# A change to a kernel

A Trainium2 kernel in raw Bass. Each change is traced through the code before it is run; then its result is given, and at the end why.

## The inputs

From the reference program:

~~~python
kernel_name = 'mk_decoder_postln_d1_seqx_r4_4f60dd'
~~~

The reference program's inputs, by name, type and shape:

~~~text
x: float32 [4, 512, 256]
ctx_1024: float32 [4, 512, 256]
L0_attn_q_w: float32 [256, 256]
L0_attn_k_w: float32 [256, 256]
L0_attn_v_w: float32 [256, 256]
L0_attn_b_w: float32 [4, 256]
L0_attn_convq_w: float32 [256, 4]
L0_attn_convk_w: float32 [256, 4]
L0_attn_convv_w: float32 [256, 4]
L0_attn_fir_s: float32 [4, 64, 3]
L0_attn_fir_l: float32 [4, 64, 31]
L0_attn_fir_wd: float32 [4, 64, 64]
L0_attn_g1_w: float32 [512, 316]
L0_attn_g1_b: float32 [512]
L0_attn_g2_w: float32 [20, 512]
L0_attn_g2_b: float32 [20]
L0_attn_value_bias: float32 [4]
L0_attn_log_temp: float32 [4]
L0_attn_floor_logit: float32 [4]
L0_attn_onorm_w: float32 [64]
L0_attn_o_w: float32 [256, 256]
L0_xattn_Wq: float32 [256, 256]
L0_xattn_bq: float32 [256]
L0_xattn_Wk: float32 [256, 256]
L0_xattn_bk: float32 [256]
L0_xattn_Wv: float32 [256, 256]
L0_xattn_bv: float32 [256]
L0_xattn_Wo: float32 [256, 256]
L0_xattn_bo: float32 [256]
L0_ffn_w_gate: int32 [768, 256]
L0_ffn_w_up: int32 [768, 256]
L0_ffn_w_down: int32 [256, 768]
~~~

## The kernel

This version passes the check below. Parts that the changes do not touch are left out, as marked.

~~~python
from contextlib import ExitStack
import numpy as np
import concourse.bass as bass
from concourse import mybir
F32 = mybir.dt.float32
I32 = mybir.dt.int32
F32R = mybir.dt.float32r
ALU = mybir.AluOpType
ACT = mybir.ActivationFunctionType
AX = mybir.AxisListType
P = 128
B, L, D = 4, 512, 256
H, DK = 4, 64
KT = D // P
TT = L // P
BT = B * TT
NJ = L // DK
CONV_K, FIR_S, FIR_L, FIR_W = 4, 3, 31, 64
LEVELS = 6
GH = 2 * D
NG = 5
HID = 768
MF = HID // P
XH, XD = 16, 16
TOPK = 6
PIECE = 8
NPIECE = D // PIECE
TOEP_BUFS = 4
HALF = L // 2
# ... lines 30 to 35 stand in the diff
    c["ident"] = np.eye(P)
    row, col = i[:, None] % DK, i[None, :] % DK
    c["above"] = (row < col)
    c["mask_upper"] = (i[None, :] >= i[:, None])
    c["level0"] = -((row % 2 == 1) & (col == row - 1)).astype(float)
    c["ident2"] = (row == col)
    c["blocks"] = (i[:, None] // DK == i[None, :] // DK)
    lev = np.zeros((P, LEVELS - 1, DK // 2))
    for k in range(1, LEVELS):
        even = i[:DK][(i[:DK] >> k) % 2 == 0]
        lev[:, k - 1, :] = ((row >> k) % 2 == 1) & ((row >> (k + 1)) == (even[None, :] >> (k + 1)))
    c["levels"] = lev.reshape(P, -1)
    heads = np.zeros((P, KT, COLS + 12))
    for m in range(KT):
        heads[i, m, 12 + 2 * m + i // DK] = 1.0
    c["heads"] = heads
    sel = np.zeros((4, B, NJ, 2, 4, B, NJ // 2))
    for par in range(2):
        sel[:, :, par::2, par] = np.eye(4 * B * (NJ // 2)).reshape(4, B, NJ // 2, 4, B, NJ // 2)
    c["select"] = sel
    t = np.arange(HALF)
    f = np.arange(P)
    dft, inv = np.zeros((HALF, 4, P)), np.zeros((P, 4, HALF))
    for par in range(2):
        w = 2 * np.pi * ((2 * f + par)[None, :] * t[:, None] % L) / L
        dft[:, 2 * par], dft[:, 2 * par + 1] = np.cos(w), -np.sin(w)
        inv[:, 2 * par], inv[:, 2 * par + 1] = 2 * np.cos(w).T / L, -2 * np.sin(w).T / L
    dft[:, 1, 0] = (-1.0) ** t
    inv[0, 0], inv[0, 1] = 1.0 / L, (-1.0) ** t / L
    c["dft"] = dft.reshape(2, P, 4 * P).transpose(1, 0, 2).reshape(P, -1)
    c["idft"] = inv.reshape(P, -1)
    z = np.ones((P, 2, XH)); z[0, 0] = 0.0
    c["not_dc"] = z.reshape(P, -1)
    c["is_dc"] = (1.0 - z).reshape(P, -1)
    row = np.zeros((P, P)); row[0, 0] = L
    c["dc_row"] = row
    return {n: np.ascontiguousarray(a.astype(np.float32).reshape(P, -1)) for n, a in c.items()}
LATE_CONST = ("dft", "idft", "not_dc", "is_dc", "dc_row")
class Signal:
    def __init__(self, sem, per_round, base=0):
        self.sem, self.n, self.base = sem, per_round, base
    def at(self, rnd, k):
        return rnd * self.n + (self.base + k)
    def two_before(self, rnd):
        return rnd * self.n + (self.base - self.n)
def carve(arena, sizes, at=0):
    out = {}
    for name, shape in sizes.items():
        n = int(np.prod(shape))
        v = arena[:, at:at + n]
        if len(shape) == 2:
            v = v.rearrange("p (a b) -> p a b", a=shape[0])
        elif len(shape) == 3:
            v = v.rearrange("p (a b c) -> p a b c", a=shape[0], b=shape[1])
        elif len(shape) == 4:
            v = v.rearrange("p (a b c d) -> p a b c d", a=shape[0], b=shape[1], c=shape[2])
        out[name] = v
        at += n
    assert at <= arena.shape[1], (at, arena.shape)
# ... lines 95 to 115 left out
def layer(nc, dr, out):
    ctx = ExitStack()
    with ctx:
        def sb(name, shape, dt=F32):
            return ctx.enter_context(nc.sbuf_tensor(name, shape, dt))
        def signals(stage, names, free, pair=False):
            return {n: Signal(nc.alloc_semaphore(name=f"{n}_{stage}"), k, (k * pair + 1) if n in free else 0)
                    for n, k in names.items()}
        def give_back(*of):
            nc.clear_and_free_semaphores([x.sem for sig in of for x in sig])
        banks = ctx.enter_context(nc.psum_tensor("bank", [P, 8, 512], F32))
        bank = [banks[:, i, :] for i in range(8)]
        def next_at():
            return (nc.sbuf_base + 31) // 32 * 32
        def rounded(name, width, at):
            return nc.alloc_sbuf_tensor_at(name, [P, width], F32R, offset=at)[:, :]
        first_ctx_in = Signal(ctx.enter_context(nc.semaphore("first_ctx_in")), 0)
        first_ceo = Signal(ctx.enter_context(nc.semaphore("first_ceo")), 0)
        v_win_at = next_at()
        v_win = sb("v_win", [P, 2, BT, D])
        short = sb("short", [P, BT, D])
        delta = sb("delta", [P, BT, D])
        arena_at = next_at()
        arena = sb("arena", [P, 30624])
        const_shapes = {n: a.shape[1] for n, a in shape_constants().items() if n not in LATE_CONST}
        const = {n: sb("c_" + n, [P, w]) for n, w in const_shapes.items()}
        ident = const["ident"]
        levels = const["levels"][:, :].rearrange("p (k c) -> p k c", k=LEVELS - 1)
        late = carve(v_win[:, :, :, :].rearrange("p two t c -> p (two t c)"), {
            "dft": (2, 4 * P), "idft": (4, HALF), "xq_w": (KT, D), "xkv_w": (KT, 2 * D), "xo_w": (KT, D),
            "ffn_int": (2, KT * HID)})
        FFN_INT = 2 * 4 * P + 4 * HALF + KT * D + KT * 2 * D + KT * D
        late.update(carve(arena, {"not_dc": (2, XH), "is_dc": (2, XH), "dc_row": (1, P)}, at=30416))
        dft, idft, xq_w, xkv_w, xo_w = (late[n] for n in ("dft", "idft", "xq_w", "xkv_w", "xo_w"))
        not_dc, is_dc, dc_row = (late[n] for n in ("not_dc", "is_dc", "dc_row"))
        qkv_at = next_at()
        qkv_w = sb("qkv_w", [P, KT, 3 * D])
        ffn = [late["ffn_int"][:, 0, :], late["ffn_int"][:, 1, :], qkv_w[:, :, :].rearrange("p k n -> p (k n)")]
        first_ctx, ceo_0 = ffn[2][:, 2 * D:6 * D].rearrange("p (t c) -> p t c", t=TT), ffn[2][:, 0:4 * D]
        ffn_w = [rounded("w_gate", KT * HID, v_win_at + 4 * FFN_INT), rounded("w_up", KT * HID, v_win_at + 4 * (FFN_INT + KT * HID)),
                 rounded("w_down", KT * HID, qkv_at)]
        wg, wu = (w.rearrange("p (k n) -> p k n", k=KT) for w in ffn_w[0:2])
        wd = ffn_w[2].rearrange("p (k n) -> p k n", k=MF)
        stats = sb("stats", [P, BT, NG, 3, H])
        unused = sb("unused", [P, 2, DK])
        def stat_of(b, n, s):
            return stats[:, bass.ds(b * TT, TT), n, s, :]
        ffn_in = Signal(ctx.enter_context(nc.semaphore("ffn_in")), 0)
        ffn_ready = Signal(ctx.enter_context(nc.semaphore("ffn_ready")), 0)
        beta_w = sb("beta_w", [P, KT, COLS])
        conv_w = sb("conv_w", [P, 6, CONV_K])
        short_w = sb("short_w", [P, KT, FIR_S])
        g1x_w = carve(arena, {"g1x_w": (KT, GH)}, at=B * NJ * D)["g1x_w"]
        g1s_w = sb("g1s_w", [P, GH])
        g1_bias = sb("g1_bias", [P, GH // P])
        g2_w = sb("g2_w", [P, GH // P, COLS])
        onorm = sb("onorm", [P, 1])
        ow_w = sb("ow_w", [P, KT, D])
        xq_b = sb("xq_b", [P, D])
        xkv_b = sb("xkv_b", [P, 2 * D])
        xo_b = sb("xo_b", [P, D])
        g2_bias = sb("g2_bias", [P, NG * H])
        gate_par = sb("gate_par", [P, 3, H])
        inv_temp = sb("inv_temp", [P, H])
        inv_temp5 = sb("inv_temp5", [P, H, NG])
        floor = sb("floor", [P, H])
# ... lines 182 to 187 stand in the diff
        loaded = Signal(ctx.enter_context(nc.semaphore("loaded")), 0)
        ready = Signal(ctx.enter_context(nc.semaphore("ready")), 0)
        scratch = sb("scratch", [P, 1])[:]
        n_loads = [0]
        WL = B * NJ * D
        filtered = arena[:, 0:WL].rearrange("p (f t c) -> p f t c", f=2, c=D)
        SHORT, DELTA, PLAIN, WIDE, LONG = range(NG)
        TOEP = 2 * DK * PIECE
        toep = [arena[:, WL + i * TOEP:WL + (i + 1) * TOEP].rearrange("p (f c) -> p f c", c=PIECE) for i in range(TOEP_BUFS)]
        A2 = carve(arena, {
            "xT": (KT, L), "kq": (2, 4, L), "k_tok": (2, TT, D), "v_sc": (TT, D),
            "above": (TT, 2, KT, DK), "cross": (TT, 2, KT, DK), "atT": (TT, 2, KT, P), "X": (TT, 2, KT, DK),
            "XT": (TT, 2, P), "Z": (2, 2, 4, DK // 2), "full": (TT, 2, KT, P),
            "S": (2, KT, P), "ss": (32,), "ks": (16,), "C": (16,), "root": (TT, H), "rn": (2, 2 * TT, H), "th": (16,),
            "v_piece": (2, PIECE, B * NJ), "fir_s": (4, DK)},
            at=WL + TOEP_BUFS * TOEP)
        s2 = signals(2, {
            "xT_in": 16, "proj": 4, "tap_last": 4, "conv": 12, "silu": 4, "squares": 2, "beta_mm": 1, "beta_rows": 1, "beta_rows_out": 1, "ssq_mm": 1, "q_rows": 1, "q_rows_out": 1,
            "k_turned": 2, "k_out": 2, "beta_th": 1, "beta_out": 1, "ss_eps": 1, "norms": 2, "c_steps": 5,
            "k_scaled": 2, "k_back": 2, "kT_out": 2, "gram": 2, "cross_out": 2,
            "attn_mm": 2, "attn_out": 4, "v_scaled": 1, "z_mm": 10, "z_out": 10, "w_mm": 10, "x_out": 24,
            "x_turned": 10, "xt_out": 12, "end_mm": 6, "full_out": 6, "ks_mm": 3, "r_out": 3,
            "u_mm": 4, "u_out": 4, "s_mm": 3, "s_out": 3, "o_mm": 4, "o_out": 4, "squared": 0, "job_red": 0, "rows_sq": 0, "rows_red": 0, "corner": 0,
            "v_copied": 1, "fir_mm": 1, "windows_out": 1, "turn_mm": 1, "fir_out": 1}, ())
        toep_in = [ctx.enter_context(nc.semaphore(f"toep_in{i}")) for i in range(TOEP_BUFS)]
        heads = const["heads"][:, :].rearrange("p (m c) -> p m c", m=KT)
        by_token = lambda x: x.rearrange("p (t c) -> p t c", t=TT)
        def load_keys_xT(sp, b):
            sp.dma_start(A2["xT"], dr["xT"][b].rearrange("(k p) t -> p k t", p=P)).then_inc(s2["xT_in"].sem, 16)
        def load_toep(sp, piece):
            i = piece % TOEP_BUFS
            for f in range(2):
                src = dr[("toep_w", "toep_l")[f]][piece]
                src = bass.AP(src.tensor, src.offset, [[PIECE, P], [1, DK * PIECE]])
                sp.dma_start(toep[i][:, f * DK:(f + 1) * DK, :].rearrange("p f c -> p (f c)"), src).then_inc(toep_in[i], 16)
        at1 = WL + TOEP_BUFS * TOEP + KT * L
        A1 = [carve(arena, {"xT": (KT, L), "acc": (KT, L), "sh": (KT, L), "v_sq": (KT, L), "sh_sq": (KT, L), "rows": (P,)},
                    at=at1 + u * 5248) for u in range(2)]
        vT = [carve(arena, {"vT": (KT, DK + L)}, at=at1 + 2 * 5248 + b * KT * (DK + L))["vT"] for b in range(B)]
        s1 = signals(1, {
            "xT_in0": 16, "xT_in1": 16, "proj": 2, "tap_last": 2, "conv": 6, "silu": 2, "v_turned": 4, "sh_turned": 2,
            "v_out": 4, "sh_out": 2, "sh_conv": 6, "v_squared": 2, "sh_squared": 2, "sums": 1, "rows_out": 1, "rows_turned": 1,
            "sums_out": 1, "pads": 0}, ())
        def tap_one(nc, acc, src, m, j):
            return nc.vector.scalar_tensor_tensor(out=acc[:, j:L], in0=src[:, 0:L - j],
                                                  scalar=conv_w[:, m, CONV_K - 1 - j:CONV_K - j], in1=acc[:, j:L],
                                                  op0=ALU.mult, op1=ALU.add)
        v_bank, sums_bank = (lambda n: bank[n % 3]), bank[3]
        first_kq, key_bank = A2["kq"][:, 0, :, :], (lambda m: bank[m % 3])
        with nc.Block() as block:
            @block.sync
            def _(sp):
                def load_xT(b):
                    sp.dma_start(A1[b % 2]["xT"], dr["xT"][b].rearrange("(k p) t -> p k t", p=P))\
                        .then_inc(s1[f"xT_in{b % 2}"].sem, 16)
                def load(dst, src):
# ... lines 244 to 257 stand in the diff
                load(beta_w[:, :, 0:H], dr["b_wT"].rearrange("(k p) n -> p k n", p=P))
                load(g2_w[:, :, 0:NG * H], dr["g2_wT"].rearrange("(k p) n -> p k n", p=P))
                load(onorm[0:DK, :], dr["onorm"].rearrange("(p a) -> p a", a=1))
                load(onorm[DK:P, :], dr["onorm"].rearrange("(p a) -> p a", a=1))
                load(ow_w[:], dr["o_wT"].rearrange("(k p) n -> p k n", p=P))
                load(xq_b[0:1, :], dr["xq_b"].rearrange("(a n) -> a n", a=1))
                load(xkv_b[0:1, :], dr["xkv_b"].rearrange("(a n) -> a n", a=1))
# ... lines 265 to 273 stand in the diff
            @block.tensor
            def _(pe):
                turned_bank = lambda w: bank[4 + w % 2]
                def project(n):
                    b, m = n // KT, n % KT
                    if m == 0:
                        pe.wait_ge(s1[f"xT_in{b % 2}"].sem, s1[f"xT_in{b % 2}"].at(b // 2, 16))
                    if n >= 3:
                        pe.wait_ge(s1["conv"].sem, 3 * (n - 2))
                    for k in range(KT):
                        i = nc.tensor.matmul(v_bank(n)[:], qkv_w[:, k, (m + 4) * P:(m + 5) * P], A1[b % 2]["xT"][:, k, :],
                                             start=(k == 0), stop=(k == KT - 1))
                    i.then_inc(s1["proj"].sem, 1)
                def turn_v(b):
                    pe.wait_ge(s1["silu"].sem, s1["silu"].at(b, 2))
                    for w in range(4):
                        if b or w >= 2:
                            pe.wait_ge(s1["v_out"].sem, 4 * b + w - 1)
                        for j in range(2):
                            for k in range(KT):
                                c = (2 * w + j) * DK
                                i = nc.tensor.transpose(turned_bank(w)[:, j * D + k * P:j * D + (k + 1) * P],
                                                        vT[b][:, k, c:c + P], ident[:])
                        i.then_inc(s1["v_turned"].sem, 1)
                def turn_short(b):
                    pe.wait_ge(s1["sh_conv"].sem, s1["sh_conv"].at(b, 6))
                    for i2 in range(2):
                        if b:
                            pe.wait_ge(s1["sh_out"].sem, s1["sh_out"].at(b - 1, i2 + 1))
                        for t in range(2):
                            for k in range(KT):
                                i = nc.tensor.transpose(bank[6 + i2][:, t * D + k * P:t * D + (k + 1) * P],
                                                        A1[b % 2]["sh"][:, k, (2 * i2 + t) * P:(2 * i2 + t + 1) * P], ident[:])
                        i.then_inc(s1["sh_turned"].sem, 1)
                def head_sums(b):
                    if b == 0:
                        pe.wait_ge(loaded.sem, 16 * n_loads[0])
                    pe.wait_ge(s1["v_squared"].sem, s1["v_squared"].at(b, 2))
                    pe.wait_ge(s1["sh_squared"].sem, s1["sh_squared"].at(b, 2))
                    if b:
                        pe.wait_ge(s1["sums_out"].sem, s1["sums_out"].at(b - 1, 1))
                    a1 = A1[b % 2]
                    rows = (a1["sh"], a1["sh_sq"], vT[b][:, :, DK:], a1["v_sq"])
                    for j in range(4):
                        for m in range(KT):
                            for t in range(TT):
                                i = nc.tensor.matmul(sums_bank[COLS * t:COLS * (t + 1), 0:P], heads[:, m, 12 - 4 * j:12 - 4 * j + COLS],
                                                     rows[j][:, m, t * P:(t + 1) * P], start=(j == 0 and m == 0),
                                                     stop=(j == 3 and m == KT - 1))
                    i.then_inc(s1["sums"].sem, 1)
                def turn_sums(b):
                    pe.wait_ge(s1["rows_out"].sem, s1["rows_out"].at(b, 1))
                    nc.tensor.transpose(sums_bank[:, P:2 * P], A1[b % 2]["rows"], ident[:]).then_inc(s1["rows_turned"].sem, 1)
# ... lines 327 to 332 stand in the diff
                    for k in range(KT):
# ... lines 334 to 343 stand in the diff
                project(6)
                turn_short(0)
                head_sums(0)
                turn_short(1)
                project(7)
                turn_sums(0)
                head_sums(1)
                turn_v(2)
                turn_sums(1)
                project_keys(0)
                project_keys(1)
                turn_v(3)
                project_keys(2)
                turn_short(2)
                turn_short(3)
                project_keys(3)
# ... lines 360 to 366 stand in the diff
                        if b >= 2:
                            act.wait_ge(s1["silu"].sem, s1["silu"].at(b - 2, 2))
                        a(A1[b % 2]["acc"][:, m, :], v_bank(KT * b + m)[:], ACT.Copy, scale=conv_w[:, m + 4, CONV_K - 1:CONV_K])\
                            .then_inc(s1["tap_last"].sem, 1)
                def silus(b):
                    for m in range(KT):
                        act.wait_ge(s1["conv"].sem, s1["conv"].at(b, 3 * m + 3))
                        a(vT[b][:, m, DK:], A1[b % 2]["acc"][:, m, :], ACT.Silu).then_inc(s1["silu"].sem, 1)
                def v_squares(b):
                    for m in range(KT):
                        act.wait_ge(s1["silu"].sem, s1["silu"].at(b, m + 1))
                        a(A1[b % 2]["v_sq"][:, m, :], vT[b][:, m, DK:], ACT.Square).then_inc(s1["v_squared"].sem, 1)
                def short_squares(b):
                    for m in range(KT):
                        act.wait_ge(s1["sh_conv"].sem, s1["sh_conv"].at(b, 3 * m + 3))
                        a(A1[b % 2]["sh_sq"][:, m, :], A1[b % 2]["sh"][:, m, :], ACT.Square).then_inc(s1["sh_squared"].sem, 1)
                def v_out(b):
                    for w in range(4):
                        act.wait_ge(s1["v_turned"].sem, s1["v_turned"].at(b, w + 1))
                        nc.scalar.copy(v_win[:, :, b * TT + w, :],
                                       bank[4 + w % 2][:].rearrange("p (t c) -> p t c", t=2)).then_inc(s1["v_out"].sem, 1)
                def short_out(b):
                    for i2 in range(2):
                        act.wait_ge(s1["sh_turned"].sem, s1["sh_turned"].at(b, i2 + 1))
                        nc.scalar.copy(short[:, b * TT + 2 * i2:b * TT + 2 * i2 + 2, :],
                                       bank[6 + i2][:].rearrange("p (t c) -> p t c", t=2)).then_inc(s1["sh_out"].sem, 1)
                def rows_out(b):
                    act.wait_ge(s1["sums"].sem, s1["sums"].at(b, 1))
                    nc.scalar.copy(A1[b % 2]["rows"], sums_bank[:, 0:P]).then_inc(s1["rows_out"].sem, 1)
                def sums_out(b):
                    act.wait_ge(s1["rows_turned"].sem, s1["rows_turned"].at(b, 1))
                    nc.scalar.copy(stats[:, b * TT:(b + 1) * TT, SHORT:PLAIN + 1:2, 0:2, :].rearrange("p t n s h -> p t n (s h)"),
                                   by_token(sums_bank[:, P:2 * P])[:, :, 0:16].rearrange("p t (n c) -> p t n c", n=2))\
                        .then_inc(s1["sums_out"].sem, 1)
                def key_tap_last(m):
                    act.wait_ge(s2["proj"].sem, m + 1)
                    if m == 0:
                        act.wait_ge(s1["silu"].sem, s1["silu"].at(2, 2))
                    a(first_kq[:, m, :], key_bank(m)[:], ACT.Copy, scale=conv_w[:, m, CONV_K - 1:CONV_K]).then_inc(s2["tap_last"].sem, 1)
                def key_silu(m):
                    act.wait_ge(s2["conv"].sem, 3 * m + 3)
                    a(first_kq[:, m, :], first_kq[:, m, :], ACT.Silu).then_inc(s2["silu"].sem, 1)
                taps_last(0)
                taps_last(1)
                silus(0)
                v_out(0)
                silus(1)
                taps_last(2)
                v_out(1)
                v_squares(0)
                short_squares(0)
                short_out(0)
                v_squares(1)
                taps_last(3)
                rows_out(0)
                short_squares(1)
                sums_out(0)
                short_out(1)
                silus(2)
                silus(3)
                v_out(2)
                rows_out(1)
                key_tap_last(0)
                sums_out(1)
                key_tap_last(1)
                v_out(3)
                key_tap_last(2)
                short_out(2)
                key_silu(0)
                short_out(3)
                key_tap_last(3)
                key_silu(1)
                key_silu(2)
                key_silu(3)
# ... lines 441 to 447 stand in the diff
                        for j in range(1, CONV_K):
                            if j == 1:
                                dve.wait_ge(s1["tap_last"].sem, s1["tap_last"].at(b, m + 1))
                            else:
                                dve.wait_ge(s1["conv"].sem, s1["conv"].at(b, 3 * m + j - 1))
                            tap_one(nc, A1[b % 2]["acc"][:, m, :], v_bank(KT * b + m), m + 4, j).then_inc(s1["conv"].sem, 1)
                def short_conv(b):
                    dve.wait_ge(s1["silu"].sem, s1["silu"].at(b, 2))
                    if b >= 2:
                        dve.wait_ge(s1["sums"].sem, s1["sums"].at(b - 2, 1))
                    for k in range(KT):
                        for j in range(FIR_S):
                            src = vT[b][:, k, DK - j:DK - j + L]
                            w = short_w[:, k, FIR_S - 1 - j:FIR_S - j]
                            if j == 0:
                                v.tensor_scalar(A1[b % 2]["sh"][:, k, :], src, w, None, ALU.mult).then_inc(s1["sh_conv"].sem, 1)
                                continue
                            dve.wait_ge(s1["sh_conv"].sem, s1["sh_conv"].at(b, FIR_S * k + j))
                            v.scalar_tensor_tensor(out=A1[b % 2]["sh"][:, k, :], in0=src, scalar=w, in1=A1[b % 2]["sh"][:, k, :],
                                                   op0=ALU.mult, op1=ALU.add).then_inc(s1["sh_conv"].sem, 1)
# ... lines 468 to 473 stand in the diff
                    for j in range(1, CONV_K):
                        if j == 1:
                            dve.wait_ge(s2["tap_last"].sem, m + 1)
                        else:
                            dve.wait_ge(s2["conv"].sem, 3 * m + j - 1)
                        tap_one(nc, first_kq[:, m, :], key_bank(m), m, j).then_inc(s2["conv"].sem, 1)
            @block.gpsimd
            def _(pool):
                g = nc.gpsimd
                for b in range(B):
                    g.memset(vT[b][:, 0, 0:DK], 0.0).then_inc(s1["pads"].sem, 1)
                    g.memset(vT[b][:, 1, 0:DK], 0.0).then_inc(s1["pads"].sem, 1)
                g.memset(beta_w[:], 0.0).then_inc(s1["pads"].sem, 1)
                g.memset(g2_w[:], 0.0).then_inc(s1["pads"].sem, 1)
                g.memset(g1s_w[:], 0.0).then_inc(s1["pads"].sem, 1)
                g.memset(xq_b[:], 0.0).then_inc(s1["pads"].sem, 1)
                g.memset(xkv_b[:], 0.0).then_inc(s1["pads"].sem, 1)
                g.memset(half_exp[:, 0, :], -0.5).then_inc(s1["pads"].sem, 1)
                g.memset(half_exp[:, 1, :], 0.5).then_inc(s1["pads"].sem, 1)
        A3 = []
        for u in range(2):
            a3 = carve(arena, {
                "xT": (KT, L), "statT": (L,),
                "hdnT": (GH // P, L), "lgr": (P,), "lg": (TT, H, NG), "mx": (TT, H), "w": (TT, H, NG),
                "sq_b": (1024,), "x": (TT, D), "pv": (TT, D), "ps": (TT, D), "pd": (TT, D), "onT": (KT, L), "ssh": (TT * H,),
                "rh": (TT * H,), "ln": (TT, 6), "mv": (TT, 2), "ve": (TT,), "rs": (TT,), "nm": (TT,)}, at=B * NJ * D + KT * GH + u * 10600)
            a3["pwl"] = a3["hdnT"].rearrange("p k c -> p (k c)").rearrange("p (f t c) -> p f t c", t=TT, f=2)
            a3["on"], a3["xr"] = a3["pv"], a3["ps"]
            A3.append(a3)
        s3 = signals(3, {
            "xT3_in0": 16, "xT3_in1": 16, "x3_in0": 16, "x3_in1": 16, "last_sq": 0, "last_red": 0, "small": 0, "roots": 0, "st_zero": 0,
            "last_root": 0, "st_turned": 1, "st_out": 1, "hdn_mm": 4, "gelu": 4, "lg_mm": 1, "lg_rows": 1, "lg_rows_out": 1,
            "lg_pre": 4, "lg_exp": 1, "lg_post": 5, "p_wl": 3, "p_v": 1, "p_sd": 3, "o_sum": 3, "mix_sq": 2, "mix_ss": 4,
            "r_head": 2, "o_turned": 2, "o_norm": 2, "oT_out": 2, "y_mm": 2, "res": 2, "ln_st": 9, "ln_rs": 1, "nm_out": 1,
            "x1_out": 4}, ())
        def load_turned_rows(sp, b):
            sp.dma_start(A3[b % 2]["xT"], dr["xT"][b].rearrange("(k p) t -> p k t", p=P)).then_inc(s3[f"xT3_in{b % 2}"].sem, 16)
        def load_rows(sp, b):
            sp.dma_start(A3[b % 2]["x"], dr["x"][b].rearrange("(t p) d -> p t d", p=P)).then_inc(s3[f"x3_in{b % 2}"].sem, 16)
        hid_bank = lambda b, m: bank[2 + m % 2] if b else bank[m]
        flat_z = A2["Z"].rearrange("p h a n c -> p (h a n c)")
        A2["R"], A2["U"] = flat_z[:, 0:D], flat_z[:, D:2 * D]
        A2["sq"] = A2["XT"].rearrange("p t e c -> p (t e c)").rearrange("p (k c) -> p k c", k=KT)
        k_sq = A2["above"].rearrange("p t e k c -> p (t e k c)")
        kq_of = lambda b: A2["kq"][:, b % 2, :, :]
        kT_of, qT_of = (lambda b: kq_of(b)[:, 0:KT, :]), (lambda b: kq_of(b)[:, KT:2 * KT, :])
        tok_of = lambda b: A2["k_tok"][:, b % 2, :, :]
        norms_of = lambda b, a: A2["rn"][:, b % 2, a * TT:(a + 1) * TT, :]
        OPENING = 8
        FIRST_OF, LAST_LEVELS = (8, 14, 20, 29, NPIECE), range(25, 29)
        pieces_of = lambda b: range(FIRST_OF[b], LAST_LEVELS[0] if b == B - 2 else FIRST_OF[b + 1])
        fir_bank = lambda n: bank[4 + n % 2 if n < OPENING else 3]
        tok_bank = lambda n: bank[2 + n % 2 if n < OPENING else 3]
        FROM_ROWS = [(SHORT, 2), (PLAIN, 2), (SHORT, 3), (PLAIN, 3)]
        JOBS = [(WIDE, 0), (LONG, 0), (DELTA, 0), (WIDE, 1), (DELTA, 1), (LONG, 1),
                (DELTA, 2), (WIDE, 2), (LONG, 2), (WIDE, 3), (LONG, 3)]
        KS_BANK, S_BANK, O_BANK = 2, 4, 5
        zw_first = (4, 0)
# ... lines 532 to 539 left out
        ident_half = lambda a: ident[half(a), half(a)]
        def branch(n, b):
# ... lines 542 to 544 left out
            return src.rearrange("p t (h c) -> p t h c", h=H)
# ... lines 546 to 551 left out
        def squares_of(j):
# ... lines 553 to 558 left out
            return x.rearrange("p (t h c) -> p t h c", t=TT, h=H) if JOBS[j][0] == DELTA else x.rearrange("p (t c) -> p t c", c=DK)
        def rows_squared(j):
            return delta[:, j * TT:(j + 1) * TT, :].rearrange("p t (h c) -> p t h c", h=H)
# ... lines 562 to 566 left out
        with nc.Block() as block:
            @block.sync
            def _(sp):
# ... lines 570 to 579 left out
                for b in range(B):
# ... lines 581 to 583 left out
                    if b == B - 1:
                        sp.wait_ge(s2["proj"].sem, s2["proj"].at(B - 1, 4))
                        sp.dma_start(first_ctx, dr["ctx"][0].rearrange("(t p) d -> p t d", p=P)).then_inc(first_ctx_in.sem, 16)
# ... lines 587 to 591 left out
                sp.dma_start(g1x_w, dr["g1x_wT"].rearrange("(k p) n -> p k n", p=P)).then_inc(g1x_in.sem, 16)
# ... lines 593 to 595 left out
                for n in ("dft", "idft"):
                    sp.dma_start(late[n].rearrange("p k f -> p (k f)"), dr["c_" + n]).then_inc(late_loaded.sem, 16)
                for n in ("xq_w", "xkv_w", "xo_w"):
                    sp.dma_start(late[n], dr[n + "T"].rearrange("(k p) n -> p k n", p=P)).then_inc(late_loaded.sem, 16)
            @block.tensor
            def _(pe):
# ... lines 602 to 606 left out
                def project(b, m):
# ... lines 608 to 613 left out
                    for k in range(KT):
                        i = mm(proj_bank(m)[:], qkv_w[:, k, m * P:(m + 1) * P], A2["xT"][:, k, :],
                               start=(k == 0), stop=(k == KT - 1))
                    i.then_inc(s2["proj"].sem, 1)
# ... lines 618 to 624 left out
                def turn_beta(b):
                    pe.wait_ge(s2["beta_rows_out"].sem, s2["beta_rows_out"].at(b, 1))
                    nc.tensor.transpose(bank[KS_BANK][:, P:2 * P], A2["R"][:, 0:P], ident[:]).then_inc(s2["beta_mm"].sem, 1)
# ... lines 628 to 654 left out
                def turn_k(b):
# ... lines 656 to 658 left out
                    for i2 in range(2):
                        for t in range(2):
                            for k in range(KT):
                                i = nc.tensor.transpose(turn_bank(i2)[:, t * D + k * P:t * D + (k + 1) * P],
                                                        kT_of(b)[:, k, (2 * i2 + t) * P:(2 * i2 + t + 1) * P], ident[:])
# ... lines 664 to 672 left out
                def turn_norms(b):
                    pe.wait_ge(s2["q_rows_out"].sem, s2["q_rows_out"].at(b, 1))
                    nc.tensor.transpose(turn_bank(0)[:, P:2 * P], A2["R"][:, P:2 * P], ident[:]).then_inc(s2["ssq_mm"].sem, 1)
                def turn_back(b, i2):
# ... lines 677 to 679 left out
                    for k in range(KT):
                        for t in range(2):
                            i = nc.tensor.transpose(bank[i2][:, (2 * k + t) * P:(2 * k + t + 1) * P],
                                                    tok_of(b)[:, 2 * i2 + t, k * P:(k + 1) * P], ident[:])
# ... lines 684 to 737 left out
                def turn_x(b, k, th):
# ... lines 739 to 744 left out
                    for t2 in range(2):
                        for e in range(2):
                            c = (2 * t2 + e) * P
                            i = nc.tensor.transpose(turn_bank(th)[:, c:c + P],
                                                    A2["X"][:, 2 * th + t2, e, :, :].rearrange("p k c -> p (k c)"), ident[:])
# ... lines 750 to 817 left out
                def updates(b, t, more):
# ... lines 819 to 827 left out
                    for h in range(H):
# ... lines 829 to 838 left out
                def outputs(b, t):
# ... lines 840 to 850 left out
                    for h in range(H):
                        for c in (0, DK):
                            i = mm(bank[O_BANK][c:c + DK, col + h * DK:col + (h + 1) * DK],
                                   A2["atT"][:, t, h % 2, h // 2, c:c + DK], A2["U"][:, h * DK:(h + 1) * DK],
                                   start=(t == 0 and h == 0), stop=(h == H - 1), skip_group_check=True)
# ... lines 856 to 932 left out
            def _(act):
                a = nc.scalar.activation
                def square(j):
# ... lines 936 to 938 left out
                    else:
                        act.wait_ge(s2["fir_out"].sem, (k + 1) * (NPIECE // H))
# ... lines 941 to 950 left out
                def tap_last(b, m):
                    act.wait_ge(s2["proj"].sem, s2["proj"].at(b, m + 1))
                    a(kq_of(b)[:, m, :], proj_bank(m)[:], ACT.Copy, scale=conv_w[:, m, CONV_K - 1:CONV_K])\
                        .then_inc(s2["tap_last"].sem, 1)
                def silu(b, m):
                    act.wait_ge(s2["conv"].sem, s2["conv"].at(b, 3 * m + 3))
                    a(kq_of(b)[:, m, :], kq_of(b)[:, m, :], ACT.Silu).then_inc(s2["silu"].sem, 1)
# ... lines 958 to 971 left out
                def beta_tanh(b):
                    act.wait_ge(s2["beta_mm"].sem, s2["beta_mm"].at(b, 1))
                    a(A2["th"].rearrange("p (t h) -> p t h", t=TT), by_token(bank[KS_BANK][:, P:2 * P])[:, :, 0:H], ACT.Tanh, scale=0.5).then_inc(s2["beta_th"].sem, 1)
                def gate_constants():
                    act.wait_ge(loaded.sem, 16 * n_loads[0])
                    a(inv_temp[:], gate_par[:, 1, :], ACT.Exp, scale=-1.0).then_inc(ready.sem, 1)
# ... lines 978 to 1085 left out
            def _(dve):
# ... lines 1087 to 1117 left out
                def q_sums(b):
                    dve.wait_ge(s2["ssq_mm"].sem, s2["ssq_mm"].at(b, 1))
                    v.tensor_scalar(A2["ss"][:, 0:16].rearrange("p (t h) -> p t h", t=TT), by_token(turn_bank(0)[:, P:2 * P])[:, :, 0:H], 1e-6, None,
                                    ALU.add).then_inc(s2["ss_eps"].sem, 1)
                def k_scale(b, i2):
                    dve.wait_ge(s2["norms"].sem, s2["norms"].at(b, 1))
                    kk = tok_of(b)[:, 2 * i2:2 * i2 + 2, :].rearrange("p t (h c) -> p (t h) c", h=H)
# ... lines 1125 to 1157 left out
                def job_rows(j):
# ... lines 1159 to 1161 left out
                    else:
                        dve.wait_ge(s2["fir_out"].sem, (k + 1) * (NPIECE // H))
# ... lines 1164 to 1218 left out
                def output_out(b, t):
# ... lines 1220 to 1226 left out
                    v.tensor_tensor(delta[:, b * TT + t, :].rearrange("p (h c) -> p h c", h=H),
                                    bank[O_BANK][:, col:col + D].rearrange("p (h c) -> p h c", h=H),
# ... lines 1229 to 1295 left out
            def _(pool):
# ... lines 1297 to 1303 left out
                def k_root(b):
                    pool.wait_ge(s2["c_steps"].sem, s2["c_steps"].at(b, 5))
                    g.tensor_tensor(A2["root"].rearrange("p t h -> p (t h)"), A2["C"], half_exp[:, 1, :], ALU.pow)\
                        .then_inc(s2["norms"].sem, 1)
                def q_roots(b):
# ... lines 1309 to 1312 left out
                    g.tensor_tensor(A2["rn"][:, b % 2, :, :].rearrange("p a h -> p (a h)"), A2["ss"],
                                    half_exp[:, :, :].rearrange("p a n -> p (a n)"), ALU.pow).then_inc(s2["norms"].sem, 1)
                def v_scale(b):
# ... lines 1316 to 1318 left out
                    g.tensor_tensor(A2["v_sc"].rearrange("p t (h c) -> p t h c", h=H),
                                    v_win[:, 1, bass.ds(b * TT, TT), :].rearrange("p t (h c) -> p t h c", h=H),
# ... lines 1321 to 1366 left out
        A4 = carve(arena, {"xeo": (2, TT * D), "ctx": (2, TT * D), "ceo": (2, TT * D)})
# ... lines 1368 to 1379 left out
        ctx_of = lambda b: A4["ctx"][:, b % 2, :].rearrange("p (t c) -> p t c", t=TT)
# ... lines 1381 to 1402 left out
        for u, (at, sg_at, h_at, xr_at, y_at, ln_at) in enumerate(((2048, 4608, 9216, 10240, 0, 5632),
                                                                  (6144, 11264, 12288, 17920, 24424, 25448))):
# ... lines 1405 to 1433 left out
        with nc.Block() as block:
            @block.sync
            def _(sp):
                def load_ctx(b):
                    if b >= 3:
                        sp.wait_ge(s4["ceo"].sem, s4["ceo"].at(b - 3, 2))
                    sp.dma_start(ctx_of(b), dr["ctx"][b].rearrange("(t p) d -> p t d", p=P))\
# ... lines 1441 to 1444 left out
                for n in ("not_dc", "is_dc", "dc_row"):
                    sp.dma_start(late[n].rearrange("p k f -> p (k f)"), dr["c_" + n]).then_inc(dc_loaded.sem, 16)
# ... lines 1447 to 1456 left out
                for w, (n, k) in zip(ffn, (("w_gateT", KT), ("w_upT", KT), ("w_downT", MF))):
                    if n == "w_downT":
                        sp.wait_ge(s4["spec_mm"].sem, spectrum(0, "c", 1) + 1)
                    sp.dma_start(w.bitcast(I32).rearrange("p (k n) -> p k n", k=k),
                                 dr[n].rearrange("(k p) n -> p k n", p=P)).then_inc(ffn_in.sem, 16)
# ... lines 1462 to 1468 left out
            def _(pe):
                mm = nc.tensor.matmul
                def statistics(b):
# ... lines 1472 to 1477 left out
                    for t in range(TT):
                        i = nc.tensor.transpose(bank[ST_BANK][0:60, t * P:(t + 1) * P],
                                                of_batch(b)[:, t, :, :, :].rearrange("p r s h -> p (r s h)"), ident[:])
# ... lines 1481 to 1504 left out
                def turn_logits(b):
                    pe.wait_ge(s3["lg_rows_out"].sem, s3["lg_rows_out"].at(b, 1))
                    nc.tensor.transpose(bank[LG_BANK][:, P:2 * P], A3[b % 2]["lgr"], ident[:]).then_inc(s3["lg_mm"].sem, 1)
                def turn_o(b):
# ... lines 1509 to 1511 left out
                    for k in range(KT):
                        for t in range(TT):
                            i = nc.tensor.transpose(turn3_bank(b, k)[:, t * P:(t + 1) * P], A3[b % 2]["on"][:, t, k * P:(k + 1) * P],
                                                    ident[:])
# ... lines 1516 to 1576 left out
                def turn_delays(p):
# ... lines 1578 to 1580 left out
                    for k in range(4):
                        i = mm(bank[TURN4_BANK][:, k * PW:(k + 1) * PW], A4["aeo"][rows_of(p), k * P:(k + 1) * P],
                               ident[rows_of(p), rows_of(p)], start=True, stop=True)
# ... lines 1584 to 1619 left out
                def turn(b):
# ... lines 1621 to 1627 left out
                    for k in range(KT):
                        for t in range(TT):
                            i = nc.tensor.transpose(x2_bank(b, k)[:, t * P:(t + 1) * P], short[:, b * TT + t, k * P:(k + 1) * P], ident[:])
# ... lines 1631 to 1738 left out
            def _(act):
# ... lines 1740 to 1827 left out
                a(A3[0]["sq_b"].rearrange("p (t h c) -> p t h c", t=TT, h=H), branch(DELTA, B - 1), ACT.Square).then_inc(s3["last_sq"].sem, 1)
# ... lines 1829 to 1893 left out
                for n, (b, m) in enumerate(steps):
# ... lines 1895 to 1898 left out
                    nc.scalar.activation(A5[u]["sg"][:, m % 2, :], gate_bank(n)[:], ACT.Silu, scale=1.0 / 127.0)\
# ... lines 1900 to 1909 left out
            def _(dve):
                v = nc.vector
                def gate_factors():
                    dve.wait_ge(loaded.sem, 16 * n_loads[0])
                    dve.wait_ge(ready.sem, 2)
                    v.tensor_copy(inv_temp5[:], over_last(inv_temp[:], NG)).then_inc(ready.sem, 1)
# ... lines 1916 to 1925 left out
                def last_delta():
# ... lines 1927 to 1930 left out
                    v.tensor_reduce(late_of(1), A3[0]["sq_b"].rearrange("p (t h c) -> p t h c", t=TT, h=H), AX.X, ALU.add)\
# ... lines 1932 to 1937 left out
                def softmax_before(b):
# ... lines 1939 to 1941 left out
                    v.tensor_tensor(flat(lg), by_token(bank[LG_BANK][:, P:2 * P])[:, :, 0:NG * H],
# ... lines 1943 to 1965 left out
                by_head = lambda x: x.rearrange("p t (h c) -> p t h c", h=H)
# ... lines 1967 to 2004 left out
                def head_norm(b):
                    u = b % 2
                    for i2 in range(2):
                        dve.wait_ge(s3["r_head"].sem, s3["r_head"].at(b, i2 + 1))
                        v.tensor_tensor(A3[u]["on"][:, 2 * i2:2 * i2 + 2, :].rearrange("p t (h c) -> p (t h) c", h=H),
# ... lines 2010 to 2267 left out
            def _(pool):
                g = nc.gpsimd
                give_back(s2.values())
                half_up = half_exp[:, 1, :].rearrange("p (t h) -> p t h", t=TT)
                def head_roots(b):
                    u = b % 2
                    for i2 in range(2):
                        part = slice(i2 * 8, i2 * 8 + 8)
                        pool.wait_ge(s3["mix_ss"].sem, s3["mix_ss"].at(b, 2 * i2 + 2))
                        g.tensor_tensor(A3[u]["rh"][:, part], A3[u]["ssh"][:, part], half_exp[:, 0, part], ALU.pow)\
                            .then_inc(s3["r_head"].sem, 1)
                def norm_roots(b):
                    u = b % 2
                    pool.wait_ge(s3["ln_st"].sem, s3["ln_st"].at(b, 9))
                    g.tensor_tensor(A3[u]["rs"], A3[u]["ve"], half_exp[:, 0, 0:TT], ALU.pow).then_inc(s3["ln_rs"].sem, 1)
# ... lines 2283 to 2292 left out
                def root(b):
                    pool.wait_ge(s4["ln_st"].sem, s4["ln_st"].at(b, 9))
                    g.tensor_tensor(A4["rs"][:, b, :], A4["ve"][:, b, :], half_exp[:, 0, 0:TT], ALU.pow).then_inc(s4["ln_rs"].sem, 1)
# ... lines 2296 to 2318 left out
                for b in range(B):
                    u = b % 2
                    pool.wait_ge(s5["ln_st"].sem, s5["ln_st"].at(b, 9))
                    nc.gpsimd.tensor_tensor(A5[u]["rs"], A5[u]["ve"], half_exp[:, 0, 0:TT], ALU.pow)\
                        .then_inc(s5["ln_rs"].sem, 1)
def kernel(**inputs):
# ... lines 2325 to 2337 left out
    arrays = {
        "x": a["x"], "xT": np.ascontiguousarray(a["x"].transpose(0, 2, 1)), "ctx": a["ctx_1024"],
        "qkv_wT": np.concatenate([turned(f"L0_attn_{n}_w") for n in "kqv"], axis=1),
        "b_wT": turned("L0_attn_b_w"),
        "conv_w": np.concatenate([a[f"L0_attn_conv{n}_w"] for n in "kqv"], axis=0),
# ... lines 2343 to 2357 left out
    dr = {n: nc.dram_tensor("in_" + n, v.shape, mybir.dt.from_np(v.dtype), kind="ExternalInput").ap()
          for n, v in arrays.items()}
    out = nc.dram_tensor("out_0", (B, L, D), F32, kind="ExternalOutput").ap()
    layer(nc, dr, out)
    r = _run(nc, [{"in_" + n: v for n, v in arrays.items()}], core_ids=[0])
    return r.results[0]["out_0"]
~~~

## The check

Each version is built for the chip and then run in the instruction-level simulator with its race detector on. The run must end, and the outputs must be finite and agree with the reference within bounds. A version can fail by a data race, a semaphore race, a deadlock, NaN or inf, wrong values, a read of memory that it has not written, or a refusal by the build. The simulator fills memory that was never written with NaN and refuses most reads of bytes that still belong to an earlier tile.

## Change 1, to the kernel above

~~~diff
--- before.py
+++ after.py
@@ -30,6 +30,7 @@
 BIG = 3.0e38
 COLS = 32
 PADS = 15
+WARM = 64
 def shape_constants():
     i = np.arange(P)
     c = {}
@@ -182,6 +183,8 @@
         keep = sb("keep", [P, H])
         half_exp = sb("half_exp", [P, 2, 16])
         first_loaded = Signal(ctx.enter_context(nc.semaphore("first_loaded")), 0)
+        v_w_in = Signal(ctx.enter_context(nc.semaphore("v_w_in")), 0)
+        taps_in = Signal(ctx.enter_context(nc.semaphore("taps_in")), 0)
         dc_loaded = Signal(ctx.enter_context(nc.semaphore("dc_loaded")), 0)
         late_loaded = Signal(ctx.enter_context(nc.semaphore("late_loaded")), 0)
         g1x_in = Signal(ctx.enter_context(nc.semaphore("g1x_in")), 0)
@@ -244,14 +247,16 @@
                     sp.dma_start(dst, src).then_inc(loaded.sem, 16)
                     n_loads[0] += 1
                 load_xT(0)
-                sp.dma_start(qkv_w[:], dr["qkv_wT"].rearrange("(k p) n -> p k n", p=P)).then_inc(first_loaded.sem, 16)
-                sp.dma_start(conv_w[:], dr["conv_w"].rearrange("(m p) j -> p m j", p=P)).then_inc(first_loaded.sem, 16)
+                sp.dma_start(conv_w[:], dr["conv_w"].rearrange("(m p) j -> p m j", p=P)).then_inc(taps_in.sem, 16)
+                load_xT(1)
+                sp.dma_start(ident[:], dr["c_ident"]).then_inc(first_loaded.sem, 16)
                 sp.dma_start(short_w[:], dr["fir_s"].rearrange("(k p) j -> p k j", p=P)).then_inc(first_loaded.sem, 16)
-                sp.dma_start(ident[:], dr["c_ident"]).then_inc(first_loaded.sem, 16)
-                load_xT(1)
                 for n in const:
                     if n != "ident":
                         load(const[n][:], dr["c_" + n])
+                sp.wait_ge(s1["proj"].sem, s1["proj"].at(0, 2))
+                load_xT(2)
+                sp.dma_start(qkv_w[:, :, 0:2 * D], dr["qkv_wT"].rearrange("(k p) n -> p k n", p=P)[:, :, 0:2 * D]).then_inc(first_loaded.sem, 16)
                 sp.wait_ge(s1["pads"].sem, PADS)
                 load(g1s_w[0:60, :], dr["g1s_wT"])
                 load(g1_bias[:], dr["g1_b"])
@@ -265,9 +270,8 @@
                 load(xo_b[:], dr["xo_b"].partition_broadcast(P))
                 load(g2_bias[:], dr["g2_b"].partition_broadcast(P))
                 load(gate_par[:, :, :].rearrange("p a h -> p (a h)"), dr["gate_par"].partition_broadcast(P))
-                for b in range(2, B):
-                    sp.wait_ge(s1["proj"].sem, s1["proj"].at(b - 2, 2))
-                    load_xT(b)
+                sp.wait_ge(s1["proj"].sem, s1["proj"].at(1, 2))
+                load_xT(3)
                 load_keys_xT(sp, 0)
                 for n in range(TOEP_BUFS):
                     load_toep(sp, n)
@@ -327,6 +331,7 @@
                 def project_keys(m):
                     if m == 0:
                         pe.wait_ge(s2["xT_in"].sem, 16)
+                        pe.wait_ge(first_loaded.sem, 16 * 3)
                         pe.wait_ge(s1["conv"].sem, s1["conv"].at(B - 1, 6))
                     elif m == 3:
                         pe.wait_ge(s2["conv"].sem, 3)
@@ -334,10 +339,14 @@
                         i = nc.tensor.matmul(key_bank(m)[:], qkv_w[:, k, m * P:(m + 1) * P], A2["xT"][:, k, :],
                                              start=(k == 0), stop=(k == KT - 1))
                     i.then_inc(s2["proj"].sem, 1)
-                pe.wait_ge(first_loaded.sem, 16 * 4)
-                pe.wait_ge(s1["pads"].sem, PADS)
+                pe.wait_ge(s1["pads"].sem, 2)
+                for _ in range(WARM):
+                    nc.tensor.matmul(bank[7][0:DK, 0:DK], vT[0][:, 0, 0:DK], vT[0][:, 1, 0:DK], start=True, stop=True)
+                pe.wait_ge(v_w_in.sem, 16)
                 for n in range(5):
                     project(n)
+                pe.wait_ge(first_loaded.sem, 16 * 2)
+                pe.wait_ge(s1["pads"].sem, PADS)
                 turn_v(0)
                 project(5)
                 turn_v(1)
@@ -360,7 +369,10 @@
             @block.scalar
             def _(act):
                 a = nc.scalar.activation
-                act.wait_ge(first_loaded.sem, 16 * 4)
+                act.dma_start(qkv_w[:, :, 2 * D:3 * D], dr["qkv_wT"].rearrange("(k p) n -> p k n", p=P)[:, :, 2 * D:3 * D]).then_inc(v_w_in.sem, 16)
+                act.wait_ge(s1["pads"].sem, PADS)
+                a(inv_temp[:], half_exp[:, 0, 0:H], ACT.Silu)
+                act.wait_ge(taps_in.sem, 16)
                 def taps_last(b):
                     for m in range(KT):
                         act.wait_ge(s1["proj"].sem, s1["proj"].at(b, m + 1))
@@ -441,7 +453,7 @@
             @block.vector
             def _(dve):
                 v = nc.vector
-                dve.wait_ge(first_loaded.sem, 16 * 4)
+                dve.wait_ge(taps_in.sem, 16)
                 dve.wait_ge(s1["pads"].sem, PADS)
                 def conv(b):
                     for m in range(KT):
@@ -468,6 +480,8 @@
                 for b in (0, 2):
                     conv(b)
                     conv(b + 1)
+                    if b == 0:
+                        dve.wait_ge(first_loaded.sem, 16 * 2)
                     short_conv(b)
                     short_conv(b + 1)
                 for m in range(4):
~~~

### Trace

1. The diff, hunk by hunk:
   - `WARM = 64` is added.
   - Semaphores `v_w_in` and `taps_in` are added.
   - The SP opening is reordered: xT(0), `conv_w` on `taps_in`, xT(1), then `ident` and `short_w` on `first_loaded`, then the constants. After a wait on `proj`, xT(2) and columns 0:512 of `qkv_w` follow, the latter also on `first_loaded`.
   - The SP tail loop over b = 2, 3 becomes a wait and xT(3).
   - `project_keys(0)` gains a wait for `first_loaded` at 48.
   - PE waits `pads` at 2, issues 64 small matmuls into bank 7, and waits `v_w_in`. After five projections it waits `first_loaded` at 32 and `pads` at 15.
   - ACT issues the DMA of `qkv_w` columns 512:768, waits `pads`, does a Silu into `inv_temp`, and waits `taps_in`.
   - DVE waits `taps_in` at the start, and `first_loaded` at 32 before `short_conv(0)`.

2. Pads. The pool increments eight times for the four `vT` buffers, then for `beta_w`, `g2_w`, `g1s_w`, `xq_b`, `xkv_b` and the two halves of `half_exp`: 8 + 7 = 15 = PADS. Value 2 follows the two memsets of `vT[0]`, exactly the bytes that the warm matmuls read. The pool waits on nothing in this block, so both thresholds are reached.

3. Warm matmuls. Both operands are [128, 64] fp32, and the output is `bank[7][0:64, 0:64]`, inside one bank. Each has start and stop, so no accumulation survives. The next user of bank 7 is `turn_short(0)` at i2 = 1, also on PE, and ACT reads it only after `sh_turned`. The Trainium skill states that matmuls start and complete in program order. Could `silus(0)` overwrite the operands? It writes `vT[b][:, m, DK:]`, and columns 0:64 are not touched. Clean.

4. `qkv_w` split. `project(n)` reads columns (m + 4)·128 to (m + 5)·128, so 512:640 and 640:768, exactly the ACT load 2D:3D. `v_w_in` has one DMA of 16 and a wait at 16. `project_keys(m)` for m = 0..3 reads 0:512, exactly the SP load. Its wait at 48 equals all three increments of `first_loaded` (`ident`, `short_w`, `qkv_w`), so it is complete. The two destinations are disjoint, and later projections stand after these waits on PE.

5. `conv_w`. ACT reads it as scale in `taps_last`, DVE in `tap_one`. Both wait `taps_in` at 16, and `taps_in` has one DMA. Closed.

6. xT buffers. Is xT(2) loaded over data still being read? It goes to `A1[0]["xT"]`, and `proj.at(0, 2)` = 2 means projections 0 and 1 are done. xT(3) goes to `A1[1]` after `proj.at(1, 2)` = 4, projections 2 and 3. PE waits `xT_in0` at 32 for n = 4, and the second load cannot start before PE has passed the first wait. No mixture is possible there.

7. Deadlock question. SP now stops at proj ≥ 2 before its remaining loads.
   - Projections 0 and 1 need xT(0), `v_w_in` and pads 2, all issued earlier or by other engines.
   - Projection 3 needs conv 3, hence `tap_last`, `taps_in` and pads.
   - Projection 4 needs xT(2), issued right after proj 2.
   - `head_sums(0)` needs every `loaded` increment, and those sit before the proj ≥ 4 wait.
   - Project(6) needs xT(3), issued after proj 4.

   The chain ends.

8. ACT's dummy Silu. `half_exp[:, 0, 0:4]` is written before pads 15, and `inv_temp` is [P, 4]. The printed rewrite is `gate_constants` on the same engine in the next block. The operand is SBUF, so it is legal.

9. `first_loaded` at 32. The increments are:
   - `ident`: 16, issued before the SP wait on `proj`.
   - `short_w`: 16, issued before it as well.
   - `qkv_w[:, :, 0:512]`: 16, issued after `sp.wait_ge(s1["proj"].sem, 2)`.

   PE waits for 32 after `project(4)`, to read `ident` in `turn_v(0)`. DVE waits for 32 after `conv(1)`, to read `short_w` in `short_conv(0)`. Must both earlier DMAs have landed before the third is issued? SP waits only on `proj`. Projections 0 and 1 wait on pads, `v_w_in` and `xT_in0`, none of which is raised by `ident` or `short_w`. So nothing holds the third DMA back until the first two are complete.

10. Can the third fill the count? The value 32 is reachable from `ident` 16 + `qkv_w` 16 with `short_w` missing, or from partial counts of all three. Being on one SP queue does not help. The Trainium skill says that completion is not FIFO per issuing engine, that a DMA's 16 increments come from up to 16 engines finishing independently, and that two in-flight DMAs sharing a semaphore can satisfy a wait before the earlier one has landed. With ten engines at three increments and one more at two, the count is 32 while another engine is still at zero, so some rows of `ident` or `short_w` may be missing. The neighbouring constants use `loaded`, which no engine waits for before these points, so they do not order these two either.

11. Could PE's or DVE's position close it? For the third DMA to be excluded it would have to be issued after the 32 waits, but its gate is proj 2, while PE's wait comes after proj 5. PE cannot reach project(4) without xT(2), issued just before the third DMA, so the third is normally outstanding when the wait is evaluated. In the earlier code `first_loaded` was waited only at its full 64, so this mixture is new. The wait at 48 is sound.

12. Weighing. Values, space, bank use and progress all hold on the printed lines. The fault is the wait at 32 on a semaphore with three unordered DMA increments, present on DVE. In timing the early small loads would usually be long finished, so values would probably be right. A checker of semaphore order should object to the wait itself, before any data is wrong. The alternative outcome is a data race on `short_w` or `ident`, which is the same hole seen from the data side. The forecast is a semaphore race, with a residual chance that same-queue DMAs are taken as ordered.

Verdict before the run: it fails with a semaphore race (chance of passing: 17 in 100).

### Result

The version failed with a semaphore race.

~~~text
SemaphoreRace: DVE (I-560) waits for semaphore $104 first_loaded >= 32, which can be met by SP (I-58) (incremented it to 16), SP (I-59) (incremented it to 32) and also by SP (I-59) (incremented it to 32), SP (I-70) (incremented it to 48): on hardware the wait may pass after either.
~~~

## Trying a fix

Steps 9 and 10 found it. The DVE wait `first_loaded >= 32` should count SP I-58 and I-59, but I-70, the `qkv_w` columns 0:512, is unordered with them. Move I-70 to `loaded`, waited in full by `head_sums(0)`.

~~~diff
--- before.py
+++ after.py
@@ -257,5 +257,5 @@
                 sp.wait_ge(s1["proj"].sem, s1["proj"].at(0, 2))
                 load_xT(2)
-                sp.dma_start(qkv_w[:, :, 0:2 * D], dr["qkv_wT"].rearrange("(k p) n -> p k n", p=P)[:, :, 0:2 * D]).then_inc(first_loaded.sem, 16)
+                load(qkv_w[:, :, 0:2 * D], dr["qkv_wT"].rearrange("(k p) n -> p k n", p=P)[:, :, 0:2 * D])
                 sp.wait_ge(s1["pads"].sem, PADS)
                 load(g1s_w[0:60, :], dr["g1s_wT"])
@@ -332,5 +332,4 @@
                     if m == 0:
                         pe.wait_ge(s2["xT_in"].sem, 16)
-                        pe.wait_ge(first_loaded.sem, 16 * 3)
                         pe.wait_ge(s1["conv"].sem, s1["conv"].at(B - 1, 6))
                     elif m == 3:
~~~

`first_loaded` now totals 32, so both waits need `ident` and `short_w` in full. `load` raises `n_loads[0]`, and `head_sums(0)` waits for that total before `project_keys(0)` on the same PE, so the weights have landed. The moved load still needs only two projections, so no cycle arises. No semaphore is added. The remaining risk is a left-out wait on either semaphore, or a second race that this one hid; both look small. Chance of passing: 88 in 100.

The patched version passed the check.

The pass confirms that no race or deadlock shows with the third load on `loaded`; the patched version was not run on a chip. The patch cures the fault: `first_loaded` totals 32. It orders slightly more than the weights need: `head_sums(0)` now also waits for `qkv_w` columns 0:512, which only `project_keys` reads in this block. A dedicated semaphore waited in `project_keys(0)` would avoid that. The other hunks were tested together, none alone.

## Why change 1 failed

The deciding rule comes from the Trainium skill's DMA page: completion is not FIFO per issuing engine, and two in-flight DMAs on one semaphore can pass an intermediate wait early. The kernel before the change waited only for all 64, so every load on the semaphore had landed. On a chip `short_conv` could read unlanded `short_w` (not run).

The trace in hindsight. Steps 9 and 10 decided it and hold. Recounted: 8 + 7 = 15 pads, 10 × 3 + 2 = 32 partial increments, and `xT_in0` at 32 for n = 4 hold too. Step 12's remark that the small loads "would usually be long finished" is a guess about timing that no run shows. Step 11 is too strict where it says that the third DMA "would have to be issued after the 32 waits": it would also be safe if it were issued after `ident` and `short_w` had landed, which is what step 9 asks. Neither order exists here, so its conclusion stands for DVE's wait. Step 9 also named PE's wait at 32; the message names only DVE's. The patched version keeps the warm matmuls, the dummy Silu and the reordered xT loads, so its pass supports steps 3, 6, 7 and 8 together, for the simulator only.

To carry over. When a wait asks for only part of a DMA semaphore's total, check that each DMA that it does not count is issued either after the wait or after the DMAs that it counts are known to have landed. Otherwise the intermediate value does not say which data is there.
